# A change to a kernel

A Trainium2 kernel in raw Bass. Each change is traced through the code before it is run; then its result is given, and at the end why.

## The inputs

From the reference program:

~~~python
kernel_name = 'mk_xattn_ffn_d1_seqx_r4_dd53a2'
~~~

The reference program's inputs, by name, type and shape:

~~~text
x: float32 [16, 100, 256]
ctx_1024: float32 [16, 361, 256]
L0_xattn_q_w: float32 [256, 256]
L0_xattn_q_b: float32 [256]
L0_xattn_k_w: float32 [256, 256]
L0_xattn_k_b: float32 [256]
L0_xattn_v_w: float32 [256, 256]
L0_xattn_v_b: float32 [256]
L0_xattn_o_w: float32 [256, 256]
L0_xattn_o_b: float32 [256]
L0_ffn_router_w: float32 [8, 256]
L0_ffn_gate_w: float32 [8, 1024, 256]
L0_ffn_up_w: float32 [8, 1024, 256]
L0_ffn_down_w: float32 [8, 256, 1024]
~~~

## The kernel

This version passes the check below. Parts that the changes do not touch are left out, as marked.

~~~python
from contextlib import ExitStack
import numpy as np
import concourse.bass as bass
from concourse import mybir
F32 = mybir.dt.float32
F32R = mybir.dt.float32r
BF16 = mybir.dt.bfloat16
I32 = mybir.dt.int32
U32 = mybir.dt.uint32
ALU = mybir.AluOpType
ACT = mybir.ActivationFunctionType
AX = mybir.AxisListType
B, S, D = 16, 100, 256
H, DH, WINDOW = 16, 16, 64
E, FF, TOPK = 8, 1024, 2
EPS = 1e-5
TOK = B * S
P = 128
DC = D // P
HC = H // DC
FC = FF // P
NPAIR = B // 2
PT = 2 * S
QH = 4
NQ = 2 * H // QH
GRP = 4
ROWS = 112
TILE = GRP * ROWS
MAXT = -(-TOK // TILE)
REGION = (MAXT + 1) * TILE
RW = D + 1
MAXTILES = TOPK * TOK // TILE + E
NEG = -1e30
WT = DC * FF
WC = WT // 2
WCH = 6
WE = 3 * WT
FIELD = 6
assert MAXTILES < 1 << FIELD
C_ID, C_ROPE = 0, 128
C_MASK = C_ROPE + 4 * S
C_HEAD = C_MASK + S
C_PAR = C_HEAD + HC
C_TRI = C_PAR + 2
C_ONE = C_TRI + 128
C_EXP = C_ONE + 128
C_BASE = C_EXP + E
C_THR = C_BASE + E
C_LT = C_THR + E * MAXT
C_ALL = C_LT + (E + 1) * E
def shape_constants():
# ... lines 52 to 70 left out
    c[:, C_THR:C_LT] = np.tile(np.where(np.arange(MAXT), TILE * np.arange(MAXT), -1), E)
# ... lines 72 to 76 left out
    col = np.arange(TILE)
    slot = np.broadcast_to(col % ROWS * GRP + col // ROWS + 1, (S, TILE)).astype(np.float32)
    return c, rows, pads, np.ascontiguousarray(slot)
def build(nc, x, ctxT, wT, bT, brow, rwT, ffw, consts, rownum, padrows, slotno, out):
    ctx = ExitStack()
    with ctx:
        def sb(name, shape, dt=F32):
            return ctx.enter_context(nc.sbuf_tensor(name, shape, dt))
        def bank(name):
            return ctx.enter_context(nc.psum_tensor(name, [P, 512], F32))
        def sem(name):
            return ctx.enter_context(nc.semaphore(name))
        att_ctx = ctx.enter_context(ExitStack())
        def att_sb(name, shape, dt=F32):
            return att_ctx.enter_context(nc.sbuf_tensor(name, shape, dt))
        slots = nc.dram_tensor("slots", (E * REGION, RW), F32, kind="Internal").ap()
# ... lines 93 to 129 left out
        before = sb("before", [S, 3, E], BF16)
# ... lines 131 to 134 left out
        wacc = sb("wacc", [S, E])
        credit = sb("credit", [1, 3 + GRP])
        table = sb("table", [1, 1])
        cnt = sb("cnt", [P, E])
# ... lines 139 to 147 left out
        plan = sb("plan", [1, E], I32)
        xin = sb("xin", [ROWS, GRP, RW])
        w_raw = sb("w_raw", [P, WE])
        w_hi0 = sb("w_hi0", [P, WE], F32R)
# ... lines 152 to 179 left out
        w_lo = [w_lo0, sb("w_lo1", [P, WE], F32R)]
        idnext = sb("idnext", [ROWS, GRP], I32)
        idnow = sb("idnow", [ROWS, GRP], I32)
        x_hi = sb("x_hi", [P, DC, TILE], F32R)
        x_lo = sb("x_lo", [P, DC, TILE], F32R)
        act = sb("act", [P, 2, TILE])
        h_sb = sb("h_sb", [P, 2, TILE])
        h_hi = sb("h_hi", [P, FC, TILE], F32R)
        h_lo = sb("h_lo", [P, FC, TILE], F32R)
        y_sb = sb("y_sb", [ROWS, GRP, D])
        yT = sb("yT", [P, DC, TILE])
        b_small = bank("b_small")
        b_proj = bank("b_proj")
        b_o = bank("b_o")
# ... lines 194 to 198 left out
        b_xt = [b_proj, b_pv]
        b_y = [b_o, b_small]
        def rank_bank(i):
            return b_pt if i == NPAIR - 2 else b_small
        wq, wk, wv, wo = (attw[:, n] for n in range(4))
        def tiles_of(engine, e):
            mask = (1 << FIELD) - 1
            word = engine.value_load(plan[0:1, bass.ds(e, 1)], min_val=0, max_val=(1 << 2 * FIELD) - 1)
            lo, hi = (engine.snap((word >> n * FIELD) & mask if n else word & mask) for n in range(2))
            return lo, hi, engine.snap((hi - 1) & mask)
        def wpart(w):
            return (w[:, 0:WT].rearrange("p (c f) -> p c f", c=DC),
                    w[:, WT:2 * WT].rearrange("p (c f) -> p c f", c=DC),
                    w[:, 2 * WT:3 * WT].rearrange("p (f d) -> p f d", d=D))
# ... lines 213 to 300 left out
        s_hlo = sem("s_hlo")
        s_down = sem("s_down")
        s_y = sem("s_y")
        s_yT = sem("s_yT")
        s_yt = sem("s_yt")
# ... lines 306 to 309 left out
        def tokens(i):
            return slice(i * PT, (i + 1) * PT)
        @block.sync
        def _(sp):
            def load_rows(n, lo, hi):
                sp.dma_start(ctx_all[:, :, lo * PT:hi * PT], ctxT[:, :, lo * PT:hi * PT]).then_inc(s_ctx[n], 16)
                sp.dma_start(x_all[:, 2 * lo:2 * hi, :], x[2 * lo:2 * hi].rearrange("b s d -> s b d")
                             ).then_inc(s_x[n], 16)
# ... lines 318 to 328 left out
            def key_blocks(i):
                sp.wait_ge(s_krot, i + 1)
                if i >= 2:
                    sp.wait_ge(s_s, NQ * (i - 1))
                for c in range(0 if i else 1, DC):
                    for h in range(HC):
                        r = slice(h * DH, (h + 1) * DH)
                        sp.dma_start(kblk[r, i % 2, c, h, :],
                                     krot[r, 2 * c:2 * c + 2, :].rearrange("p b s -> p (b s)")
                                     ).then_inc(s_kblk[c], 16)
            def store_x2(i):
                sp.wait_ge(s_x2, i + 1)
                sp.dma_start(out[tokens(i), :].rearrange("(b s) d -> s b d", b=2),
                             x_all[:, 2 * i:2 * i + 2, :]).then_inc(s_out, 16)
            def second_weights(k):
                sp.wait_ge(s_wlo, k + 1)
                sp.dma_start(w_raw[:, k * WC:(k + 1) * WC],
                             ffw[1][:, k * WC:(k + 1) * WC]).then_inc(s_raw[k], 16)
# ... lines 347 to 364 left out
            sp.dma_start(xin[:, :, :].rearrange("p g w -> p (g w)"),
                         slots[0:TILE, :].rearrange("(p g) w -> p (g w)", g=GRP)).then_inc(s_early, 16)
            store_x2(NPAIR - 1)
            def write_tail(e):
                n = sp.value_load(counti[0:1, e:e + 1], min_val=0, max_val=TOK)
                row = nc.s_assert_within(n + e * REGION, 0, E * REGION - TILE)
                sp.dma_start(slots[bass.ds(row, TILE), :].rearrange("(p g) w -> p (g w)", g=GRP),
                             padrows.rearrange("(p g) w -> p (g w)", g=GRP)).then_inc(s_tails[e % 2], 16)
            sp.wait_ge(s_tail, 1)
            write_tail(0)
# ... lines 375 to 377 left out
            def load(e, t, lo):
                sp.wait_ge(s_xt[DC - 1], t + 1)
                sp.wait_ge(s_id, t + 1)
                row = nc.s_assert_within(e * REGION + (t - lo) * TILE, 0, E * REGION - TILE)
                sp.dma_start(xin[:, :, :].rearrange("p g w -> p (g w)"),
                             slots[bass.ds(row, TILE), :].rearrange("(p g) w -> p (g w)", g=GRP)
                             ).then_inc(s_in, 16)
            sp.wait_ge(s_first, 1)
# ... lines 386 to 406 left out
            sp.dma_start(xin[:, :, :].rearrange("p g w -> p (g w)"),
                         slots[0:TILE, :].rearrange("(p g) w -> p (g w)", g=GRP)).then_inc(s_in, 16)
            added = sp.to_reg(16 * GRP * total)
            sp.wait_ge(s_pad, 16)
            sp.wait_ge(s_out, 16 * NPAIR)
            sp.wait_ge(s_add, added)
        @block.tensor
        def _(pe):
            def quad(n):
                return n // (H // QH), n % (H // QH)
            def scores(i, n):
                N = NQ * i + n
# ... lines 419 to 423 left out
                if N == 0:
                    pe.wait_ge(s_setup, 2)
                    pe.wait_ge(s_kblk[c], 16 * QH)
                elif n in (0, HC // QH) or N == 1:
                    pe.wait_ge(s_kblk[c], 16 * HC * (i + 1))
                if N >= 3:
# ... lines 430 to 436 left out
            def probs_transpose(N):
                pe.wait_ge(s_p, N + 1)
                if N:
                    pe.wait_ge(s_pTc, N)
                for h in range(QH):
                    m = pe.transpose(b_pt[0:S, h * S:(h + 1) * S], probs[:, N % 3, h, :], ident[0:S, 0:S])
                m.then_inc(s_pT, 1)
# ... lines 444 to 459 left out
            def xn_transpose(i):
                if i == 0:
                    pe.wait_ge(s_cst, 16)
                pe.wait_ge(s_xn, i + 1)
                small_free()
                for b in range(2):
                    for c in range(DC):
                        m = pe.transpose(b_small[:, (2 * c + b) * S:(2 * c + b + 1) * S],
                                         xn[:, b, c * P:(c + 1) * P], ident[0:S, 0:S])
                m.then_inc(s_xnT, 1)
                small_use(s_xnTc, i + 1)
            last_small = []
            def small_free():
                if last_small:
                    pe.wait_ge(*last_small[0])
            def small_use(s, v):
                last_small[:] = [(s, v)]
            def project(i, w, rhs, done):
                for c in range(DC):
                    for k in range(DC):
                        m = pe.matmul(b_proj[:, c * PT:(c + 1) * PT], w[:, k, c * P:(c + 1) * P], rhs(k),
                                      start=(k == 0), stop=(k == DC - 1))
                m.then_inc(done, 1)
            def k_project(i):
                if i == 0:
                    pe.wait_ge(s_wk, 32)
                pe.wait_ge(s_ctx[min(i, 2)], 16)
                if i >= 1:
                    pe.wait_ge(s_vc, i)
                project(i, wk, lambda k: ctx_all[:, k, tokens(i)], s_k)
            def q_project(i):
                if i == 0:
                    pe.wait_ge(s_wq, 16)
                pe.wait_ge(s_xnTc, i + 1)
                pe.wait_ge(s_kc, i + 1)
                project(i, wq, lambda k: xnT[:, k, :], s_q)
            def v_project(i):
                if i == 0:
                    pe.wait_ge(s_w, 16 * 4)
                pe.wait_ge(s_qc, i + 1)
                for b in range(2):
                    for k in range(DC):
                        t = i * PT + b * S
                        m = pe.matmul(b_proj[0:S, b * D:(b + 1) * D], ctx_all[:, k, t:t + S], wv[:, k, :],
                                      start=(k == 0), stop=(k == DC - 1))
                m.then_inc(s_v, 1)
            def den_transpose(r):
                pe.wait_ge(s_rx, r + 1)
                small_free()
                for c in range(DC):
                    m = pe.transpose(b_small[:, c * S:(c + 1) * S],
                                     rdenx[:, c * HC:(c + 1) * HC, :].rearrange("p h d -> p (h d)"),
                                     ident[0:S, 0:S])
                m.then_inc(s_rT, 1)
                small_use(s_rTc, r + 1)
            def o_project(r):
                i, b = divmod(r, 2)
                pe.wait_ge(s_att, r + 1)
                if b == 0 and i:
                    pe.wait_ge(s_x2, i)
                if r == 2 * NPAIR - 1:
                    pe.wait_ge(s_x2a, 1)
                for k in range(DC):
                    m = pe.matmul(b_o[0:S, b * D:(b + 1) * D], att[:, b, k, :], wo[:, k, :],
                                  start=(k == 0), stop=(k == DC - 1))
                m.then_inc(s_o, 1)
# ... lines 526 to 538 left out
            def route_logits(i):
                pe.wait_ge(s_x2Tc, i + 1)
                small_free()
                for b in range(2):
                    for c in range(DC):
                        m = pe.matmul(b_small[0:S, b * E:(b + 1) * E], xn2T[:, b, c, :], rw_sb[:, c, :],
                                      start=(c == 0), stop=(c == DC - 1))
                m.then_inc(s_lg, 1)
                small_use(s_lgc, i + 1)
# ... lines 548 to 570 left out
            def warm(count):
                for _ in range(count):
                    pe.matmul(b_s[0][0:S, 0:QH * S], ident_bf[0:S, 0:S], mask_bf[0:S].rearrange("p h s -> p (h s)"),
                              start=True, stop=True)
            def early_tile(c):
                pe.wait_ge(s_early, 16)
                for g in range(GRP):
                    pe.matmul(b_xt[c][:, g * ROWS:(g + 1) * ROWS], xin[:, g, c * P:(c + 1) * P],
                              ident[0:ROWS, 0:ROWS], is_transpose=True, start=(g == 0), stop=False,
                              skip_group_check=True)
            def late_rows(i, halves=range(2)):
                last = i == NPAIR - 1
                pe.wait_ge(s_xrl, i - NPAIR + 3)
                k = i - NPAIR + 2
                for b in halves:
                    pe.wait_ge(s_hotA if b else s_hot, k + 1)
                    for c in range(DC):
                        for rows in (xr_hi, xr_lo):
                            m = pe.matmul(b_xt[c][:, 0:TILE], rows[:, i % 2, b, c * P:(c + 1) * P],
                                          onehot[:, 2 * k + b, :],
                                          start=False, stop=(last and b == 1 and rows is xr_lo),
                                          skip_group_check=True)
                        if last and b == 1:
                            m.then_inc(s_xt[c], 1)
            def idle(count):
                for _ in range(count):
                    pe.matmul(b_s[0][:, 0:QH * S], blank[:, 0:P], blank[:, :], start=True, stop=True)
            pe.wait_ge(s_blank, 1)
            idle(16)
            for i in range(-1, NPAIR + 2):
                cur, nxt, prv, old = 0 <= i < NPAIR, i + 1 < NPAIR, 0 <= i - 1 < NPAIR, 0 <= i - 2
                for n in range(NQ):
                    N = NQ * i + n
# ... lines 604 to 611 left out
                    if n == 5 and 0 <= i - 2 < NPAIR:
                        ranks(i - 2)
                    if n == 5 and i == NPAIR:
                        early_tile(0)
                    if n == 2 and prv and i < NPAIR:
                        den_transpose(2 * i - 1)
                    if n == 0 and 0 <= i - 2 < NPAIR - 1:
                        x2_transpose(i - 2)
                    if n == 0 and i == NPAIR + 1:
                        warm(1)
                    if n == (4 if i == 0 else 3) and nxt:
                        if i < 0:
                            idle(3)
                        q_project(i + 1)
                        if i < 0:
                            idle(6)
                    if 0 <= N - 2 < NQ * NPAIR:
                        probs_transpose(N - 2)
                    if n == 1 and i == NPAIR:
                        den_transpose(2 * i - 1)
                    if n == 6 and cur:
                        den_transpose(2 * i)
                    if n == 0 and prv:
                        o_project(2 * i - 2)
                    if n == 6 and nxt:
                        v_project(i + 1)
                    if n == (0 if i < 1 else 1) and nxt:
                        k_project(i + 1)
                    if n == (2 if i == 0 else 1) and nxt:
                        if i < 0:
                            idle(10)
                        xn_transpose(i + 1)
                    if n == 3 and prv:
                        o_project(2 * i - 1)
                    if n % 4 in (0, 1) and 0 <= N - 3 < NQ * NPAIR:
                        values(N - 3)
                    if n == 2 and 0 <= i - 2 < NPAIR:
                        route_logits(i - 2)
                    if n == 2 and i == NPAIR:
                        warm(4)
                    if n == 2 and i == NPAIR + 1:
                        early_tile(1)
                        late_rows(NPAIR - 2, (0,))
                        warm(1)
            pe.wait_ge(s_rkc, NPAIR - 1)
            for k, counts in enumerate((before[:, 0, :], chosen[:, 0, :], chosen[:, 1, :])):
                m = pe.matmul(b_pt[:, 0:E], ones_bf[0:S, :], counts, start=(k == 0), stop=(k == 2))
            m.then_inc(s_cnt, 1)
            late_rows(NPAIR - 2, (1,))
            warm(2)
            late_rows(NPAIR - 1)
            pe.wait_ge(s_wpair, NPAIR)
            for k, part in enumerate((wacc[:, :], whalf[:, 0, :], whalf[:, 1, :])):
                m = pe.matmul(b_o[:, 0:E], cst[0:S, C_ONE:C_ONE + P], part, start=(k == 0), stop=(k == 2))
            m.then_inc(s_wsum, 1)
            def tile_transpose(t):
                pe.wait_ge(s_in, 16 * t)
                for c in range(DC):
                    for g in range(GRP):
                        m = pe.transpose(b_xt[c][:, g * ROWS:(g + 1) * ROWS], xin[:, g, c * P:(c + 1) * P],
                                         ident[0:ROWS, 0:ROWS])
                    m.then_inc(s_xt[c], 1)
            def hidden(par, t, f):
                cols = slice(f * P, (f + 1) * P)
                for which, banks, done in ((0, b_gate, s_gate), (1, b_up, s_up)):
                    wh, wl = wpart(w_hi[par])[which], wpart(w_lo[par])[which]
                    o = banks[f % 2][:, 0:TILE]
                    for c in range(DC):
                        if f == 0 and which == 0:
                            pe.wait_ge(s_xhi, DC * t + c + 1)
                        pe.matmul(o, wl[:, c, cols], x_hi[:, c, :], start=(c == 0), stop=False)
                        pe.matmul(o, wh[:, c, cols], x_hi[:, c, :], start=False, stop=False)
                        if f == 0 and which == 0:
                            pe.wait_ge(s_xlo, DC * t + c + 1)
                        m = pe.matmul(o, wh[:, c, cols], x_lo[:, c, :], start=False, stop=(c == DC - 1))
                    m.then_inc(done, 1)
            def project_down(par, t, f, groups=range(GRP)):
                pe.wait_ge(s_hlo, FC * t + f + 1)
                if f == 0:
                    pe.wait_ge(s_y, GRP * t + GRP)
                wh, wl = wpart(w_hi[par])[2], wpart(w_lo[par])[2]
                for g in groups:
                    o = b_y[g // 2][0:ROWS, g % 2 * D:(g % 2 + 1) * D]
                    for k, (left, right) in enumerate(((h_hi, wh), (h_hi, wl), (h_lo, wh))):
                        m = pe.matmul(o, left[:, f, g * ROWS:(g + 1) * ROWS], right[:, f, :],
                                      start=(f == 0 and k == 0 and g % 2 == 0), stop=(f == FC - 1 and k == 2),
                                      skip_group_check=True)
                    if f == FC - 1 and g % 2:
                        m.then_inc(s_down, 1)
            def columns_down(e, par, t, f, chunks=range(DC)):
                pe.wait_ge(s_hlo, FC * t + f + 1)
                if e == 0 and f == FC // 2:
                    pe.wait_ge(s_wlo, WCH)
                if f == 0:
                    pe.wait_ge(s_y, GRP * t + GRP)
                wh, wl = wpart(w_hi[par])[2], wpart(w_lo[par])[2]
                for c in chunks:
                    for k, (left, right) in enumerate(((wh, h_hi), (wl, h_hi), (wh, h_lo))):
                        m = pe.matmul(b_y[c][:, 0:TILE], left[:, f, c * P:(c + 1) * P], right[:, f, :],
                                      start=(f == 0 and k == 0), stop=(f == FC - 1 and k == 2))
                    if f == FC - 1:
                        m.then_inc(s_down, 1)
            def output_transpose(t):
                pe.wait_ge(s_yT, DC * t + DC)
                for g in range(GRP):
                    for c in range(DC):
                        m = pe.transpose(b_xt[g // 2][0:ROWS, g % 2 * D + c * P:g % 2 * D + (c + 1) * P],
                                         yT[:, c, g * ROWS:(g + 1) * ROWS], ident[:, :])
                    if g % 2:
                        m.then_inc(s_yt, 1)
            def block(t, e, par, last, lo):
                for f in range(FC):
                    if f >= 2:
                        pe.wait_ge(s_h, FC * t + f - 1)
                    if f == FC - 1 and not last:
                        tile_transpose(t + 1)
                    hidden(par, t, f)
                    if f == 0:
                        output_transpose(lo if last else t)
                    if f >= 3 and last:
                        project_down(par, t, f - 3)
                    elif f >= 3:
                        columns_down(e, par, t, f - 3)
                if not last:
                    for c in range(DC):
                        for f in range(FC - 3, FC):
                            columns_down(e, par, t, f, (c,))
                    return
                for f in range(FC - 3, FC - 1):
                    project_down(par, t, f, range(2))
                project_down(par, t, FC - 1, range(2))
                for f in range(FC - 3, FC - 1):
                    project_down(par, t, f, range(2, GRP))
                project_down(par, t, FC - 1, range(2, GRP))
                tile_transpose(t + 1)
            warm(2)
            pe.wait_ge(s_first, 1)
            for e in range(E):
                lo, hi, _ = tiles_of(pe, e)
                pe.wait_ge(s_wlo, WCH * (e + 1) if e else WCH - 1)
                with pe.Fori(lo, hi) as t:
                    block(t, e, e % 2, e == E - 1, lo)
        @block.scalar
        def _(act_e):
            a = act_e
            a.dma_start(attw[:, 1], wT[:, 1]).then_inc(s_wk, 16)
            a.dma_start(attb[:, :, :], bT).then_inc(s_wk, 16)
            a.dma_start(attw[:, 0], wT[:, 0]).then_inc(s_wq, 16)
            a.wait_ge(s_blank, 1)
            nc.scalar.activation(table[:, :], blank[0:1, 0:1], ACT.Exp)
            def evac_proj(i, which, ready, done):
                a.wait_ge(ready, i + 1)
                if i >= 1:
                    a.wait_ge(s_krot if which else s_qrot, i)
                for c in range(DC):
                    m = nc.scalar.activation(proj[:, which, 2 * c:2 * c + 2, :],
                                             b_proj[:, c * PT:(c + 1) * PT].rearrange("p (b s) -> p b s", b=2),
                                             ACT.Identity, bias=attb[:, which, c:c + 1])
                m.then_inc(done, 1)
            def den_copy(r):
                a.wait_ge(s_rT, r + 1)
                if r >= 1:
                    a.wait_ge(s_att, r)
                nc.scalar.copy(rdenT[:, :, :].rearrange("p c s -> p (c s)"),
                               b_small[:, 0:DC * S]).then_inc(s_rTc, 1)
            def xn_copy(i):
                a.wait_ge(s_xnT, i + 1)
                if i >= 1:
                    a.wait_ge(s_q, i)
                nc.scalar.copy(xnT[:, :, :].rearrange("p c t -> p (c t)"),
                               b_small[:, 0:DC * PT]).then_inc(s_xnTc, 1)
            def x2_copy(i):
                a.wait_ge(s_x2T, i + 1)
                if i >= 1:
                    a.wait_ge(s_lg, i)
                nc.scalar.copy(xn2T[:, :, :, :].rearrange("p b c s -> p (b c s)"),
                               b_small[:, 0:DC * PT]).then_inc(s_x2Tc, 1)
            def top_exponentials(i):
                a.wait_ge(s_dl, i + 1)
                if i >= 2:
                    a.wait_ge(s_wpair, i - 1)
                nc.scalar.activation(etop[:, i % 2], delta[:, i % 2], ACT.Exp).then_inc(s_et, 1)
            def near_columns(i):
                k = i - NPAIR + 2
                a.wait_ge(s_here, k + 1)
                a.wait_ge(s_slot, 16)
                nc.scalar.activation(onehot[:, 2 * k + 1, :], slot_sb[:, :], ACT.Abs, bias=here[:, 1:2], scale=-1.0
                                     ).then_inc(s_abs, 1)
                a.wait_ge(s_abs, k + 1)
                nc.scalar.activation(onehot[:, 2 * k + 1, :], onehot[:, 2 * k + 1, :], ACT.Relu, bias=1.0, scale=-1.0
                                     ).then_inc(s_hotA, 1)
            def rows_high(i):
                a.wait_ge(s_xr, i + 1)
                nc.scalar.copy(xr_hi[:, i % 2], xrow[:, i % 2, :, 0:D]).then_inc(s_xrh, 1)
            def weights_high(e, par, k):
                a.wait_ge(s_raw[k], 16 * (e + 2))
                cols = slice(k * WC, (k + 1) * WC)
                nc.scalar.copy(w_hi[1 - par][:, cols], w_raw[:, cols]).then_inc(s_whi, 1)
            a.wait_ge(s_wk, 32)
            for i in range(-1, NPAIR + 2):
                cur, nxt, prv = 0 <= i < NPAIR, i + 1 < NPAIR, 0 <= i - 1 < NPAIR
                for n in range(NQ):
                    N = NQ * i + n
                    if n == 2 and prv:
                        den_copy(2 * i - 1)
                    if n == 6 and cur:
                        den_copy(2 * i)
                    if 0 <= N - 2 < NQ * NPAIR:
                        M = N - 2
                        a.wait_ge(s_pT, M + 1)
                        if M >= 3:
                            a.wait_ge(s_pv, M - 2)
                        nc.scalar.copy(probsT[:, M % 3].rearrange("p h s -> p (h s)"),
                                       b_pt[0:S, 0:QH * S]).then_inc(s_pTc, 1)
                    if n == 5 and 0 <= i - 2 < NPAIR:
                        top_exponentials(i - 2)
                    if n == 2 and i == NPAIR:
                        rows_high(NPAIR - 2)
                    if n == 0 and 0 <= i - 2 < NPAIR:
                        x2_copy(i - 2)
                    if n == 0 and i == NPAIR + 1:
                        rows_high(NPAIR - 1)
                        near_columns(NPAIR - 2)
                    if cur:
                        a.wait_ge(s_max, N + 1)
                        if N >= 3:
                            a.wait_ge(s_pT, N - 2)
                        r = 2 * i + n // 4
                        if n % 4 == 0 and r >= 2:
                            a.wait_ge(s_rx, r - 1)
                        for h in range(QH):
                            k = n % 4 * QH + h
                            m = nc.scalar.activation(probs[:, N % 3, h, :], b_s[N % 3][0:S, h * S:(h + 1) * S],
                                                     ACT.Exp, bias=negmax[:, N % 4, h:h + 1],
                                                     accum_out=psums[:, r % 2, k:k + 1])
                        m.then_inc(s_p, 1)
                    if n == 2 and 0 <= i - 2 < WCH:
                        weights_high(-1, 1, i - 2)
                    if n == (2 if i == 0 else 1) and nxt:
                        xn_copy(i + 1)
                    if n == (0 if i < 0 else 1) and nxt:
                        evac_proj(i + 1, 1, s_k, s_kc)
                    if n == 0 and i < 0:
                        a.wait_ge(s_cst, 16)
                        nc.scalar.copy(ident_bf[:, :], cst[:, C_ID:C_ID + P]).then_inc(s_setup, 1)
                        nc.scalar.copy(mask_bf[:, :, :], cst[:, C_MASK:C_MASK + S].unsqueeze(1)
                                       .to_broadcast([P, QH, S])).then_inc(s_setup, 1)
                    if n == (3 if i == 0 else 2) and nxt:
                        evac_proj(i + 1, 0, s_q, s_qc)
            near_columns(NPAIR - 1)
            def x_high(t):
                for c in range(DC):
                    a.wait_ge(s_xt[c], t + 1 + c)
                    nc.scalar.copy(x_hi[:, c, :], b_xt[c][:, 0:TILE]).then_inc(s_xhi, 1)
            def silu(t, f):
                a.wait_ge(s_gate, FC * t + f + 1)
                nc.scalar.activation(act[:, f % 2, :], b_gate[f % 2][:, 0:TILE], ACT.Silu).then_inc(s_act, 1)
            def hidden_high(t, f):
                a.wait_ge(s_h, FC * t + f + 1)
                nc.scalar.copy(h_hi[:, f, :], h_sb[:, f % 2, :]).then_inc(s_hhi, 1)
            def reload(e, k):
                a.wait_ge(s_wlo, WCH * (e + 1) + k + 1)
                a.dma_start(w_raw[:, k * WC:(k + 1) * WC],
                            ffw[e + 2][:, k * WC:(k + 1) * WC]).then_inc(s_raw[k], 16)
            def take_output(t, e):
                a.wait_ge(s_idnow, t + 1)
                a.wait_ge(s_mean, 1)
                for n in range(GRP):
                    if n % 2 == 0:
                        a.wait_ge(s_down, 2 * t + n // 2 + 1)
                    nc.scalar.activation(y_sb[:, n, :], b_y[n // 2][0:ROWS, n % 2 * D:(n % 2 + 1) * D],
                                         ACT.Copy, scale=meanw[0:ROWS, e:e + 1]).then_inc(s_y, 1)
            def take_columns(t, e):
                a.wait_ge(s_mean, 1)
                for c in range(DC):
                    a.wait_ge(s_down, DC * t + c + 1)
                    nc.scalar.activation(yT[:, c, :], b_y[c][:, 0:TILE], ACT.Copy, scale=meanw[:, e:e + 1]
                                         ).then_inc(s_yT, 1)
            def take_rows(t):
                a.wait_ge(s_idnow, t)
                for n in range(GRP // 2):
                    a.wait_ge(s_yt, 2 * t + n + 1)
                    nc.scalar.copy(y_sb[:, 2 * n:2 * n + 2, :].rearrange("p g d -> p (g d)"), b_xt[n][0:ROWS, :]
                                   ).then_inc(s_y, 2)
            def step(t, e, par, split, again, follow):
                for f in range(FC):
                    silu(t, f)
                    hidden_high(t, f)
                    if f == 0 and follow:
                        take_rows(t)
                    if split and f < WCH:
                        weights_high(e, par, f)
                    if split and again and 1 <= f <= WCH:
                        reload(e, f - 1)
                if e == E - 1:
                    take_output(t, e)
                a.wait_ge(s_up, FC * (t + 1))
                x_high(t + 1)
                if e < E - 1:
                    take_columns(t, e)
            def expert(e, par, again):
                lo, hi, end = tiles_of(a, e)
                step(lo, e, par, True, again, e > 0)
                with a.If(end - lo), a.Fori(lo + 1, hi) as t:
                    step(t, e, par, False, False, True)
            def last_expert(e, par):
                lo, hi, end = tiles_of(a, e)
                step(lo, e, par, False, False, True)
                with a.If(end - lo), a.Fori(lo + 1, hi) as t:
                    step(t, e, par, False, False, False)
            x_high(0)
            nc.scalar.activation(table[:, :], cst[0:1, C_ONE:C_ONE + 1], ACT.Silu)
            a.wait_ge(s_first, 1)
            for e in range(E - 1):
                expert(e, e % 2, e + 2 < E)
            last_expert(E - 1, 1)
        @block.vector
        def _(v):
            V = nc.vector
            links = [0]
            def link(ins):
                links[0] += 1
                ins.then_inc(dve, 1)
                v.wait_ge(dve, links[0])
            def bc(ap, shape):
                return ap.to_broadcast(shape)
            V.memset(blank[:, :], 0.0).then_inc(s_blank, 1)
            link(V.memset(before[:, :, :], 0.0))
            def norm_stats(src, st, m, done):
                for b in range(2):
                    V.bn_stats(st[:, b, :], src[:, b, :]).then_inc(dve, 1)
                    links[0] += 1
                v.wait_ge(dve, links[0])
                for b in range(2):
                    ins = V.bn_aggr(m[:, b, :], st[:, b, :])
                ins.then_inc(done, 1)
            def xn_stats(i):
                v.wait_ge(s_x[min(i, 2)], 16)
                norm_stats(x_all[:, 2 * i:2 * i + 2, :], stats, mv, s_var)
            def xn_write(i):
                v.wait_ge(s_rstd, i + 1)
                if i:
                    v.wait_ge(s_xnT, i)
                for b in range(2):
                    ins = V.tensor_scalar(xn[:, b, :], x_all[:, 2 * i + b, :], mv[:, b, 0:1], rstd[:, b:b + 1],
                                          ALU.subtract, ALU.mult)
                ins.then_inc(s_xn, 1)
            rope = cst[:, C_ROPE:C_ROPE + 4 * S].rearrange("p (t s) -> p t s", t=4)
            def rotate(i, which, ready, o, done):
                v.wait_ge(ready, i + 1)
                src, sw = proj[:, which], swap[:, which]
                link(V.stream_shuffle(sw, src, [p ^ (DH // 2) for p in range(32)]))
                V.tensor_tensor(src, src, bc(rope[:, 2 * which:2 * which + 1, :], [P, 2 * DC, S]), ALU.mult)
                link(V.tensor_tensor(sw, sw, bc(rope[:, 2 * which + 1:2 * which + 2, :], [P, 2 * DC, S]), ALU.mult))
                V.tensor_tensor(o, src, sw, ALU.add).then_inc(done, 1)
            def k_rotate(i):
                if i:
                    for q in s_kblk:
                        v.wait_ge(q, 16 * HC * i)
                rotate(i, 1, s_kc, krot[:, :, :], s_krot)
            def small_constants():
                v.wait_ge(s_cst2, 16)
                V.tensor_copy(tri_bf[:, :], cst[:, C_TRI:C_TRI + P]).then_inc(s_setup2, 1)
                V.tensor_copy(ones_bf[:, :], cst[:, C_ONE:C_ONE + P]).then_inc(s_setup2, 1)
            def first_key_blocks(half):
                v.wait_ge(s_krot, 1)
                v.wait_ge(s_zero, 3)
                for h in range(half * QH, (half + 1) * QH):
                    V.tensor_scalar(kblk[:, 0, 0, h, :], krot[:, 0:2, :].rearrange("p b s -> p (b s)"),
                                    cst[:, C_HEAD + h:C_HEAD + h + 1], None, ALU.mult).then_inc(s_kblk[0], 16)
            def q_rotate(i):
                if i >= 2:
                    v.wait_ge(s_s, NQ * (i - 1))
                rotate(i, 0, s_qc, qrot[:, i % 2], s_qrot)
            def v_write(i):
                v.wait_ge(s_v, i + 1)
                if i >= 2:
                    v.wait_ge(s_pv, NQ * (i - 1))
                V.tensor_tensor(v_sb[:, i % 2], b_proj[0:S, 0:2 * D].rearrange("p (b d) -> p b d", b=2),
                                bc(biasrow[:, 0:1, :], [S, 2, D]), ALU.add).then_inc(s_vc, 1)
            def den(r):
                v.wait_ge(s_p, 4 * r + 4)
                link(V.reciprocal(rden[:, r % 2, :], psums[:, r % 2, :]))
                if r:
                    v.wait_ge(s_rT, r)
                V.tensor_copy(rdenx[:, :, :], bc(rden[:, r % 2, :].unsqueeze(2), [S, H, DH])).then_inc(s_rx, 1)
# ... lines 998 to 1010 left out
            def residual(i):
                v.wait_ge(s_o, 2 * i + 2)
                xs = x_all[:, 2 * i:2 * i + 2, :]
                v.wait_ge(s_xob, i + 1)
                ins = V.tensor_tensor(xs, b_o[0:S, 0:2 * D].rearrange("p (b d) -> p b d", b=2), xs, ALU.add)
                ins.then_inc(s_x2, 1)
                v.wait_ge(s_x2, i + 1)
                norm_stats(xs, stats2, mv2, s_var2)
# ... lines 1019 to 1034 left out
            def rows_write(i):
                v.wait_ge(s_rstd2, i + 1)
                if i >= 2:
                    v.wait_ge(s_scat[i % 2], 16 * TOPK * 2 * (i // 2))
                for b in range(2):
                    V.tensor_copy(xrow[:, i % 2, b, D:RW].bitcast(I32), rows_sb[0:S, 2 * i + b:2 * i + b + 1])
                    ins = V.tensor_scalar(xrow[:, i % 2, b, 0:D], x_all[:, 2 * i + b, :], mv2[:, b, 0:1],
                                          rstd2[:, b:b + 1], ALU.subtract, ALU.mult)
                ins.then_inc(s_xr, 1)
            def choose(i):
                v.wait_ge(s_lg, i + 1)
                V.tensor_copy(logits[:, :, :].rearrange("p b e -> p (b e)"), b_small[0:S, 0:2 * E]).then_inc(s_lgc, 1)
                v.wait_ge(s_lgc, i + 1)
                for b in range(2):
                    V.max(top[:, i, b, :], logits[:, b, :]).then_inc(dve, 1)
                    links[0] += 1
                v.wait_ge(dve, links[0])
                for b in range(2):
                    V.max_index(topi[:, b, :], top[:, i, b, :], logits[:, b, :]).then_inc(dve, 1)
                    links[0] += 1
            def choose_masks(i):
                v.wait_ge(dve, links[0])
                link(V.tensor_copy(choice[:, :, :].rearrange("p k b -> p b k"), topi[:, :, 0:TOPK]))
                m = sel[:, i]
                if i < NPAIR - 1:
                    V.tensor_copy(before[:, 0, :], before[:, 2, :])
                link(V.tensor_tensor(m, bc(cst[0:S, C_EXP:C_EXP + E].unsqueeze(1), [S, 4, E]),
                                     bc(choice[:, :, :].rearrange("p k b -> p (k b)").unsqueeze(2), [S, 4, E]),
                                     ALU.is_equal))
            def last_counts():
                m = sel[:, NPAIR - 1]
                V.tensor_tensor(chosen[:, :, :], m[:, 0:2, :], m[:, 2:4, :], ALU.add).then_inc(s_ch, 1)
            def choose_counts(i):
                m = sel[:, i]
                link(V.tensor_tensor(chosen[:, :, :], m[:, 0:2, :], m[:, 2:4, :], ALU.add))
                link(V.tensor_tensor(before[:, 1, :], before[:, 0, :], chosen[:, 0, :], ALU.add))
                V.tensor_tensor(before[:, 2, :], before[:, 1, :], chosen[:, 1, :], ALU.add).then_inc(s_ch, 1)
            def places(i):
                v.wait_ge(s_rk, i + 1)
                V.tensor_tensor(place[:, :, :], rank_bank(i)[0:S, 0:2 * E].rearrange("p (b e) -> p b e", b=2),
                                bc(cst[0:S, C_BASE:C_BASE + E].unsqueeze(1), [S, 2, E]), ALU.add
                                ).then_inc(s_rkc, 1)
                v.wait_ge(s_rkc, i + 1)
            def destinations(i):
                m = sel[:, i]
                for k in range(TOPK):
                    ins = V.tensor_tensor(placed[:, 2 * k:2 * k + 2, :], m[:, 2 * k:2 * k + 2, :], place[:, :, :], ALU.mult)
                link(ins)
                link(V.tensor_reduce(dest[:, :], placed[:, :, :], AX.X, ALU.add))
                if i >= 2:
                    v.wait_ge(s_scat[i % 2], 16 * TOPK * 2 * (i // 2))
                V.tensor_copy(desti[:, i % 2, :], dest[:, :]).then_inc(s_dest, 1)
            def rows_low(i):
                v.wait_ge(s_xrh, i - NPAIR + 3)
                V.tensor_tensor(xr_lo[:, i % 2], xrow[:, i % 2, :, 0:D], xr_hi[:, i % 2], ALU.subtract
                                ).then_inc(s_xrl, 1)
            def here_columns(i):
                v.wait_ge(s_rk, i + 1)
                if i == NPAIR - 1:
                    v.wait_ge(s_ch, NPAIR)
                    v.wait_ge(s_abs, 1)
                V.scalar_tensor_tensor(out=here[:, :],
                                       in0=rank_bank(i)[0:S, 0:2 * E].rearrange("p (b e) -> p b e", b=2)[:, :, 0],
                                       scalar=1.0, in1=chosen[:, :, 0], op0=ALU.add, op1=ALU.mult
                                       ).then_inc(s_here, 1)
            def hot_column(i):
                k = i - NPAIR + 2
                v.wait_ge(s_here, k + 1)
                v.wait_ge(s_slot, 16)
                V.tensor_tensor(onehot[:, 2 * k, :], slot_sb[:, :], bc(here[:, 0:1], [S, TILE]), ALU.is_equal
                                ).then_inc(s_hot, 1)
            def top_differences(i):
                if i >= 2:
                    v.wait_ge(s_et, i - 1)
                if i < NPAIR - 1:
                    V.tensor_tensor(delta[:, i % 2].rearrange("p k b -> p b k"), top[:, i, :, 0:TOPK],
                                    bc(top[:, i, :, 0:1], [S, 2, TOPK]), ALU.subtract).then_inc(s_dl, 1)
                    return
                for b in range(2):
                    ins = V.tensor_scalar(delta[:, i % 2, :, b], top[:, i, b, 0:TOPK], top[:, i, b, 0:1],
                                          rstd2[:, b:b + 1], ALU.subtract, ALU.mult)
                ins.then_inc(s_dl, 1)
            def weights_low(e, par, k):
                v.wait_ge(s_whi, WCH * (e + 1) + k + 1)
                cols = slice(k * WC, (k + 1) * WC)
                V.tensor_tensor(w_lo[1 - par][:, cols], w_raw[:, cols], w_hi[1 - par][:, cols],
                                ALU.subtract).then_inc(s_wlo, 1)
            for n, free in enumerate((s_xt[DC - 1], s_id, s_id) + (s_y,) * GRP):
                V.memset(credit[:, n:n + 1], 0.0).then_inc(free, 1)
            V.memset(yT[:, :, :].rearrange("p c t -> p (c t)"), 0.0).then_inc(s_yT, DC)
# ... lines 1125 to 1132 left out
            for i in range(-1, NPAIR + 2):
                cur, nxt, prv, old = 0 <= i < NPAIR, i + 1 < NPAIR, 0 <= i - 1 < NPAIR, 0 <= i - 2
                for n in range(NQ):
                    N = NQ * i + n
# ... lines 1137 to 1211 left out
            def x_low(t):
                for c in range(DC):
                    v.wait_ge(s_xhi, DC * t + c + 1)
                    V.tensor_tensor(x_lo[:, c, :], b_xt[c][:, 0:TILE], x_hi[:, c, :], ALU.subtract).then_inc(s_xlo, 1)
            def take_ids(t):
                v.wait_ge(s_in, 16 * t)
                V.tensor_copy(idnext[:, :], xin[:, :, D:RW].rearrange("p g w -> p (g w)").bitcast(I32)
                              ).then_inc(s_id, 1)
            def gated(t, f):
                v.wait_ge(s_up, FC * t + f + 1)
                v.wait_ge(s_act, FC * t + f + 1)
                V.tensor_tensor(h_sb[:, f % 2, :], b_up[f % 2][:, 0:TILE], act[:, f % 2, :], ALU.mult).then_inc(s_h, 1)
            def hidden_low(t, f):
                v.wait_ge(s_hhi, FC * t + f + 1)
                V.tensor_tensor(h_lo[:, f, :], h_sb[:, f % 2, :], h_hi[:, f, :], ALU.subtract).then_inc(s_hlo, 1)
            def step(t, e, par, split):
                for f in range(FC):
                    gated(t, f)
                    hidden_low(t, f)
                    if split and f < WCH:
                        weights_low(e, par, f)
                    if f == FC - 2:
                        v.wait_ge(s_idnow, t + 1)
                        take_ids(t + 1)
                x_low(t + 1)
            def expert(e, par):
                lo, hi, end = tiles_of(v, e)
                step(lo, e, par, True)
                with v.If(end - lo), v.Fori(lo + 1, hi) as t:
                    step(t, e, par, False)
            def last_expert(e, par):
                lo, hi, _ = tiles_of(v, e)
                with v.Fori(lo, hi) as t:
                    step(t, e, par, False)
# ... lines 1246 to 1258 left out
        def _(g):
            G = nc.gpsimd
# ... lines 1261 to 1264 left out
            def inverse_deviation(i, var, m, v_e, o, done, used):
                g.wait_ge(var, i + 1)
                if i:
                    g.wait_ge(used, i)
                G.tensor_scalar(v_e[:, :], m[:, :, 1], EPS, None, ALU.add).then_inc(pool_self, 1)
                ps[0] += 1
                g.wait_ge(pool_self, ps[0])
                G.tensor_tensor(o[:, :], v_e[:, :], eps_exp[0:S, :], ALU.pow).then_inc(done, 1)
            def pool_link(ins):
                ins.then_inc(pool_self, 1)
                ps[0] += 1
                g.wait_ge(pool_self, ps[0])
# ... lines 1277 to 1297 left out
            def scatter(i, columns=range(TOPK * 2)):
                g.wait_ge(s_dest, i + 1)
                if i == 0:
                    g.wait_ge(s_pre, 16)
                if i == NPAIR - 2:
                    g.wait_ge(s_early, 16)
                for c in columns:
                    G.indirect_dma_start(slots, bass.IndirectOffsetOnAxis(desti[:, i % 2, c:c + 1], 0),
                                         xrow[:, i % 2, c % 2, :], None).then_inc(s_scat[i % 2], 16)
# ... lines 1307 to 1330 left out
            G.dma_start(idnext[:, :].bitcast(F32),
                        slots[0:TILE, D:RW].rearrange("(p g) w -> p (g w)", g=GRP),
                        allow_slow_non_contiguous=True).then_inc(s_ids0, 16)
            g.wait_ge(s_ids0, 16)
# ... lines 1335 to 1339 left out
            with g.Fori(0, total) as t:
                taken, added = g.to_reg(t + 2), g.to_reg(16 * GRP * (t + 1))
                copied, groups = g.to_reg(t + 1), [g.to_reg(GRP * (t + 1) + 1 + n) for n in range(GRP)]
                g.wait_ge(s_first, 1)
                g.wait_ge(s_id, taken)
                G.tensor_copy(idnow[:, :], idnext[:, :]).then_inc(s_idnow, 1)
                g.wait_ge(s_first, 1)
                g.wait_ge(s_idnow, copied)
                for n in range(GRP):
                    g.wait_ge(s_first, 1)
                    g.wait_ge(s_y, groups[n])
                    G.indirect_dma_start(out, bass.IndirectOffsetOnAxis(idnow[:, n:n + 1], 0), y_sb[:, n, :], None,
                                         bounds_check=TOK + TILE - 1, oob_is_err=True,
                                         compute_op=ALU.add).then_inc(s_add, 16)
                g.wait_ge(s_first, 1)
                g.wait_ge(s_add, added)
def kernel(**inputs):
    import concourse.bacc as _bacc
    from concourse.bass_utils import run_bass_kernel_spmd as _run
    def arr(n):
        return np.asarray(inputs[n])
    def chunks(w):
        t = np.swapaxes(w, -1, -2)
        t = t.reshape(t.shape[:-2] + (t.shape[-2] // P, P, t.shape[-1]))
        return np.ascontiguousarray(np.swapaxes(t, -3, -2))
# ... lines 1365 to 1376 left out
    args = [nc.dram_tensor(f"in_{k}", a.shape, mybir.dt.from_np(a.dtype), kind="ExternalInput").ap()
            for k, a in host.items()]
    out = nc.dram_tensor("out_0", (TOK + TILE, D), F32, kind="ExternalOutput").ap()
# ... lines 1380 to 1383 left out
~~~

## The check

Each version is built for the chip and then run in the instruction-level simulator with its race detector on. The run must end, and the outputs must be finite and agree with the reference within bounds. A version can fail by a data race, a semaphore race, a deadlock, NaN or inf, wrong values, a read of memory that it has not written, or a refusal by the build. The simulator fills memory that was never written with NaN and refuses most reads of bytes that still belong to an earlier tile.

## Change 1, to the kernel above

~~~diff
--- before.py
+++ after.py
@@ -691,12 +691,12 @@
                     pe.wait_ge(s_y, GRP * t + GRP)
                 wh, wl = wpart(w_hi[par])[2], wpart(w_lo[par])[2]
                 for g in groups:
-                    o = b_y[g // 2][0:ROWS, g % 2 * D:(g % 2 + 1) * D]
+                    o = b_y[g % 2][0:ROWS, g // 2 * D:(g // 2 + 1) * D]
                     for k, (left, right) in enumerate(((h_hi, wh), (h_hi, wl), (h_lo, wh))):
                         m = pe.matmul(o, left[:, f, g * ROWS:(g + 1) * ROWS], right[:, f, :],
-                                      start=(f == 0 and k == 0 and g % 2 == 0), stop=(f == FC - 1 and k == 2),
+                                      start=(f == 0 and k == 0 and g < 2), stop=(f == FC - 1 and k == 2),
                                       skip_group_check=True)
-                    if f == FC - 1 and g % 2:
+                    if f == FC - 1:
                         m.then_inc(s_down, 1)
             def columns_down(e, par, t, f, chunks=range(DC)):
                 pe.wait_ge(s_hlo, FC * t + f + 1)
@@ -710,7 +710,7 @@
                         m = pe.matmul(b_y[c][:, 0:TILE], left[:, f, c * P:(c + 1) * P], right[:, f, :],
                                       start=(f == 0 and k == 0), stop=(f == FC - 1 and k == 2))
                     if f == FC - 1:
-                        m.then_inc(s_down, 1)
+                        m.then_inc(s_down, GRP // DC)
             def output_transpose(t):
                 pe.wait_ge(s_yT, DC * t + DC)
                 for g in range(GRP):
@@ -728,21 +728,20 @@
                     hidden(par, t, f)
                     if f == 0:
                         output_transpose(lo if last else t)
-                    if f >= 3 and last:
-                        project_down(par, t, f - 3)
-                    elif f >= 3:
+                    if f >= 5 and last:
+                        project_down(par, t, f - 5)
+                    elif f >= 3 and not last:
                         columns_down(e, par, t, f - 3)
                 if not last:
                     for c in range(DC):
                         for f in range(FC - 3, FC):
                             columns_down(e, par, t, f, (c,))
                     return
-                for f in range(FC - 3, FC - 1):
-                    project_down(par, t, f, range(2))
-                project_down(par, t, FC - 1, range(2))
-                for f in range(FC - 3, FC - 1):
-                    project_down(par, t, f, range(2, GRP))
-                project_down(par, t, FC - 1, range(2, GRP))
+                for g in range(GRP):
+                    if g >= DC:
+                        pe.wait_ge(s_y, GRP * t + GRP + g - DC + 1)
+                    for f in range(FC - 5, FC):
+                        project_down(par, t, f, (g,))
                 tile_transpose(t + 1)
             warm(2)
             pe.wait_ge(s_first, 1)
@@ -877,14 +876,13 @@
                 a.wait_ge(s_idnow, t + 1)
                 a.wait_ge(s_mean, 1)
                 for n in range(GRP):
-                    if n % 2 == 0:
-                        a.wait_ge(s_down, 2 * t + n // 2 + 1)
-                    nc.scalar.activation(y_sb[:, n, :], b_y[n // 2][0:ROWS, n % 2 * D:(n % 2 + 1) * D],
+                    a.wait_ge(s_down, GRP * t + n + 1)
+                    nc.scalar.activation(y_sb[:, n, :], b_y[n % 2][0:ROWS, n // 2 * D:(n // 2 + 1) * D],
                                          ACT.Copy, scale=meanw[0:ROWS, e:e + 1]).then_inc(s_y, 1)
             def take_columns(t, e):
                 a.wait_ge(s_mean, 1)
                 for c in range(DC):
-                    a.wait_ge(s_down, DC * t + c + 1)
+                    a.wait_ge(s_down, GRP * t + GRP // DC * (c + 1))
                     nc.scalar.activation(yT[:, c, :], b_y[c][:, 0:TILE], ACT.Copy, scale=meanw[:, e:e + 1]
                                          ).then_inc(s_yT, 1)
             def take_rows(t):
~~~

### Trace

1. The hunks in order.
   - `project_down`: group g moves to `b_y[g % 2]`, columns `g // 2 * D`. `start` is set for g < 2 at f 0, and every group increments `s_down` at f = FC-1.
   - `columns_down`: the `s_down` increment becomes `GRP // DC` = 2.
   - `block`, f loop: for the last expert `project_down` lags by 5 instead of 3. The `elif` gains `not last`.
   - `block`, tail: a loop over g with f 3..7 inside, plus a PE wait on `s_y` for g 2 and 3.
   - `take_output`: waits `GRP * t + n + 1` and reads from the new bank and columns.
   - `take_columns`: waits `GRP * t + GRP // DC * (c + 1)`.

2. Layout. The banks are `b_y = [b_o, b_small]`, each 512 fp32. Writer: g 0 → b_o 0:256, g 1 → b_small 0:256, g 2 → b_o 256:512, g 3 → b_small 256:512. Reader in `take_output`: n 0 → `b_y[0]`, 0:256; n 1 → `b_y[1]`, 0:256; n 2 → `b_y[0]`, 256:512; n 3 → `b_y[1]`, 256:512. Destination `y_sb[:, n, :]` is unchanged. The formulas agree for all four, and the slices stay inside a 2 KiB bank.

3. Does each accumulation begin properly, given that `start` clears a whole bank? The Trainium skill (PSUM) says the first-matmul flag clears the written-bits of the whole bank over the quadrants written, and a later unflagged matmul overwrites where bits are clear. All groups write 112 rows, hence the same four quadrants. At f 0: g 0 k 0 clears b_o and overwrites 0:256; k 1, 2 accumulate. g 1 does the same in b_small. g 2 k 0 has no start: b_o 256:512 bits are clear, so it overwrites; k 1, 2 add. g 3 likewise in b_small. No flagged write follows until the next tile, so nobody's bits are cleared mid-sum. With the old `g % 2 == 0` test, g 2 would have cleared g 0, but `g < 2` avoids that.

4. Is every f covered exactly once in the last expert? Loop f 5, 6, 7 calls `project_down` for 0, 1, 2 with all groups. Tail: `range(FC - 5, FC)` = 3, 4, 5, 6, 7 for each g. That makes eight f for every group. `start` needs f 0, which occurs only in the loop; `stop` and the increment occur at f 7 only in the tail. For `last` with f 3 or 4, `elif f >= 3 and not last` is false, so no `columns_down` slips in. For the other experts f 3..7 gives columns 0..4 and the tail 5..7, as before.

5. `s_down` counts. Last expert: four calls at f 7, one increment each: 4 per tile. Other experts: two chunks of 2: 4 per tile. Tile 0: `take_columns` waits 2, then 4. Tile 3: base 12, waits 14 and 16. Last expert at its smallest t, 7: base 28, `take_output` waits 29, 30, 31, 32, matched by g 0..3. All increments come from PE matmuls, which complete in order, so no count can be met by another group's increment. An increment of 2 on a compute instruction is the form already printed in `take_rows`, `then_inc(s_y, 2)`. Printed waiters on `s_down` are only these two functions.

6. `s_y` base. Vector credits give 4. `take_rows(t)` adds 4 for tile t-1, skipped at t 0. So after it `s_y` = 4t + 4. In the last expert, first trip lo: `step(lo, ..., True)` runs `take_rows(lo)`, giving 4·lo + 4. Then `take_output(lo)` goes to 4·lo + 8. Later trips have follow False and start at 4t + 4. For t 7: base 32; the new waits are g 2: 32+2-2+1 = 33, and g 3: 34. Value 33 is reached only after the n 0 activation, 34 only after n 1. No other printed increment of `s_y` exists between them.

7. PSUM collisions in the tail, t 7. PE finishes g 0 (b_o), `s_down` 29; ScalarE reads b_o 0:256 while PE writes g 1 in b_small. PE wants g 2 in b_o: the wait for 33 holds until the read is complete. ScalarE n 1 reads b_small after `s_down` 30, while PE writes b_o; g 3 in b_small waits for 34. ScalarE n 2 waits 31 and reads b_o while PE writes b_small. n 3 waits 32, after all of them. PE then goes to `tile_transpose`, which writes `b_xt = [b_proj, b_pv]`: other banks. Next tile: `project_down` at f 0 waits 4(t+1)+4 = 36, all four reads done. The read of b_o 0:256 while g 2's sum is still open is a synchronised read in mid-accumulation, which the skill's PSUM page allows; g 2 then adds to its own columns, whose bits stay set.

8. Can the new PE wait deadlock? PE at g 2 needs `take_output` n 0. Its waits: `s_idnow` ≥ t+1, `s_mean` ≥ 1, `s_down` ≥ 4t+1. The last is given by g 0, already issued. ScalarE reaches it after silu and `hidden_high` for f 0..7, fed by PE hidden, all issued before the tail; its `s_up` wait and `x_high(t + 1)` come afterwards. `s_mean` was already necessary in expert 0, where `take_columns(0)` waits on it.

9. `s_idnow` ≥ t+1: GpSimd trip t needs `s_id` ≥ t+2, and `take_ids(t)` in VectorE's preceding step supplies that. It also needs trip t-1 to be finished, whose `s_y` waits reach 4t + 4, present before PE's f 0 projection passes. VectorE's `take_ids(t + 1)` at f 6 needs the load of tile t+1, which depends on `tile_transpose(t)` and `s_id`, not on this tail. No cycle closes.

10. Do longer-lived h values suffer from the lag of 5? `h_hi` and `h_lo` have FC = 8 slots. The rewrite of slot 0 for t+1 follows `s_gate` of `hidden(t + 1, 0)`, which PE issues after the whole tail. `h_sb` and the gate/up banks are not read by the projection. The weights `w_hi[1]`, `w_lo[1]` have no writer during `last_expert` (`split` False on both engines). `project_down` still waits `s_hlo` at FC·t + f + 1 for each f, before its first read, including the tail.

11. Removed waits: only the `n % 2 == 0` condition, replaced by a wait for every n. y_sb reuse still rests on `s_idnow` ≥ t+1, after `s_add` of the previous trip. GpSimd's group n waits 4(t+1)+1+n, met when the activation for n completes; the order n 0..3 is unchanged.

12. Legality: ScalarE reads PSUM and writes SBUF fp32 as before, and matmul shapes are 112 × 256 into one bank. The register-valued wait has the same form as `GRP * t + GRP`. `last_residual` and `weight_sums` are left out; they belong to earlier phases by name and nothing is supposed of them.

13. Weighing. No fault was found. The riskiest new access is PE's g 2 write into b_o beside ScalarE's read of group 0 in the same bank; `pe.wait_ge(s_y, GRP * t + GRP + g - DC + 1)` closes it with the right values 4t+5 and 4t+6. The forecast is that this version passes.

Verdict before the run: it passes the check (chance of passing: 91 in 100).

### Result

The version passed the check. It also gave the right result on a Trainium2 chip.

## Why change 1 passed

A near version failed with a data race:

~~~text
PsumBankConflict: PSUM bank conflict (core 0): Activation READ(b_o) and the earlier PE WRITE(b_o) both use PSUM bank 2, partitions 0-31, and nothing orders them: the earlier instruction is PE instruction #2162 and engine Activation is only synchronized with PE instructions through #2143.
Prior Instruction I-4016 :  PE Matmult wait:S[s_hlo]>=R[PE_tmp_3911] out=[dt.float32@b_o_set+256:[[512, 112], [1, 256]]] in=[dt.float32r@w_hi1_set+5120:[[6144, 128], [1, 256]], dt.float32r@h_hi_set+2016:[[3584, 128], [1, 112]]] start_tensor_calc=False stop_tensor_calc=False tile_size=(128, 128) tile_position=(0, 0) 
[cut]
~~~

From that version to this one:

~~~diff
--- before.py
+++ after.py
@@ -739,4 +739,6 @@
                     return
                 for g in range(GRP):
+                    if g >= DC:
+                        pe.wait_ge(s_y, GRP * t + GRP + g - DC + 1)
                     for f in range(FC - 5, FC):
                         project_down(par, t, f, (g,))
~~~

The riskiest place is group 2 of the last expert. `o = b_y[g % 2][0:ROWS, g // 2 * D:(g // 2 + 1) * D]` puts groups 0 and 2 in the same bank, b_o. ScalarE reads group 0 once `s_down` allows it, while PE goes on to the later groups. `pe.wait_ge(s_y, GRP * t + GRP + g - DC + 1)` keeps this right: group 2 waits for 4t+5, which the activation for n = 0 produces, and group 3 waits for 4t+6, from n = 1.

The near version lacks that line. Its message names a PE write at `b_o_set+256`, weights at 5120 = 4096 + 4·256 and `h_hi_set+2016` = 4·448 + 2·112: group 2, f = 4, k = 0. Counting matmuls, #2143 to #2162 is 19: 15 for group 1, 3 for group 2 at f = 3, then this one. So #2143 is likely the last matmul of group 0, and the reader likely the n = 0 activation.

The message reports a shared bank and partitions, not shared columns. The Trainium skill's PSUM page gives the same rule: two engines must be ordered per bank and quadrant, even at disjoint columns. Sums survive because `g < 2` starts each bank once.

The trace in hindsight. Step 7 decided it, with step 6 supplying the values: for t = 7 the base is 32, and groups 2 and 3 wait for 33 and 34. Recounted, both hold, as do the `s_down` waits 29 to 32 in step 5 and the f coverage in step 4. The pass settles the deadlock doubt of step 8 for the test's input, and the chip's right result supports the accumulation argument of step 3. Step 12 sets the left-out `last_residual` and `weight_sums` aside by name, but the finding does not rest on them.

To carry over. When a change interleaves accumulation groups over PSUM banks so that a later group reuses a bank whose earlier group another engine is evacuating, check for a wait on that evacuation before the later group's first matmul there after the earlier group's completion signal, even at disjoint columns. Check also that, of the groups open at once in one bank and quadrant, only the first group issued sets `start`.
